# Re-timing the attention steps: softmax division, query/key normalisation and gated-FFN filler moved to other places in the hand-written order

A Trainium2 kernel in Tile, reviewed for correctness before it was run.

## The reference

~~~python
import numpy as np
import jax
import jax.numpy as jnp
def _softmax(x, axis=-1):
    return jax.nn.softmax(x, axis=axis)
def _gelu(x):
    return jax.nn.gelu(x, approximate=True)
def _silu(x):
    return jax.nn.silu(x)
def _sigmoid(x):
    return jax.nn.sigmoid(x)
def _layernorm(x, axis=-1, eps=1e-05):
    m = jnp.mean(x, axis=axis, keepdims=True)
    v = jnp.var(x, axis=axis, keepdims=True)
    return (x - m) / jnp.sqrt(v + eps)
def _scatter_add(tgt, idx, src, axis=0):
    return tgt.at[idx].add(src)
def _segment_sum(src, seg, n):
    return jax.ops.segment_sum(src, seg, n)
kernel_name = 'mk_seq_postln_d1_jaxref_r8_eced0c'
def setup_inputs(seed: int=0):
    np.random.seed(seed)
    _w = jnp.asarray
    def _L0_attn_setup():
        import jax, jax.numpy as jnp
        import numpy as np
        import math
        B, S, DM = (1, 256, 512)
        H, HKV, HD = (32, 8, 128)
        EPS = 1e-06
        NEG_INF = -1e+30
        def _alibi_slopes(n_heads: int) -> np.ndarray:
            start = 2 ** (-2 ** (-(math.log2(n_heads) - 3)))
            return np.array([start * start ** i for i in range(n_heads)], dtype=np.float32)
        def _rmsnorm(t, w):
            tf = t.astype(jnp.float32)
            inv = jax.lax.rsqrt(jnp.mean(tf * tf, axis=-1, keepdims=True) + EPS)
            return (tf * inv * w).astype(t.dtype)
        key = jax.random.key(seed)
        ks = jax.random.split(key, 5)
        std = 0.02
        return {'x': jax.random.normal(ks[0], (B, S, DM), dtype=jnp.float32), 'Wq': jax.random.normal(ks[1], (H * HD, DM), dtype=jnp.float32) * std, 'Wk': jax.random.normal(ks[2], (HKV * HD, DM), dtype=jnp.float32) * std, 'Wv': jax.random.normal(ks[3], (HKV * HD, DM), dtype=jnp.float32) * std, 'Wo': jax.random.normal(ks[4], (H * HD, DM), dtype=jnp.float32).T * (std / math.sqrt(2 * 32)), 'q_norm_w': jnp.ones((HD,), dtype=jnp.float32), 'k_norm_w': jnp.ones((HD,), dtype=jnp.float32)}
    _L0_attn_in = _L0_attn_setup()
    def _L0_ffn_setup():
        import jax, jax.numpy as jnp
        import numpy as np
        D_MODEL = 512
        D_FF = 1376
        def _dequant_linear(x, w_int, scale):
            return jnp.einsum('bsd,fd->bsf', x, w_int.astype(x.dtype)) * scale
        key = jax.random.key(seed)
        ks = jax.random.split(key, 7)
        x = jax.random.normal(ks[0], (2, 256, D_MODEL), dtype=jnp.float32)
        gate_w = jax.random.randint(ks[1], (D_FF, D_MODEL), -127, 127, dtype=jnp.int32)
        up_w = jax.random.randint(ks[2], (D_FF, D_MODEL), -127, 127, dtype=jnp.int32)
        down_w = jax.random.randint(ks[3], (D_MODEL, D_FF), -127, 127, dtype=jnp.int32)
        gate_s = jax.random.uniform(ks[4], (D_FF,), dtype=jnp.float32) * 0.01 + 0.001
        up_s = jax.random.uniform(ks[5], (D_FF,), dtype=jnp.float32) * 0.01 + 0.001
        down_s = jax.random.uniform(ks[6], (D_MODEL,), dtype=jnp.float32) * 0.01 + 0.001
        return {'x': x, 'gate_w': gate_w, 'gate_s': gate_s, 'up_w': up_w, 'up_s': up_s, 'down_w': down_w, 'down_s': down_s}
    _L0_ffn_in = _L0_ffn_setup()
    _d = {'L0_attn_x': _L0_attn_in['x'], 'L0_attn_Wq': _L0_attn_in['Wq'], 'L0_attn_Wk': _L0_attn_in['Wk'], 'L0_attn_Wv': _L0_attn_in['Wv'], 'L0_attn_Wo': _L0_attn_in['Wo'], 'L0_attn_q_norm_w': _L0_attn_in['q_norm_w'], 'L0_attn_k_norm_w': _L0_attn_in['k_norm_w'], 'L0_ffn_gate_w': _L0_ffn_in['gate_w'], 'L0_ffn_gate_s': _L0_ffn_in['gate_s'], 'L0_ffn_up_w': _L0_ffn_in['up_w'], 'L0_ffn_up_s': _L0_ffn_in['up_s'], 'L0_ffn_down_w': _L0_ffn_in['down_w'], 'L0_ffn_down_s': _L0_ffn_in['down_s']}
    _x0 = _d['L0_attn_x']
    _d['L0_attn_x'] = jax.random.normal(jax.random.fold_in(jax.random.key(seed), 1), (2, 512, 512), dtype=_x0.dtype)
    del _x0
    return _d
def reference(L0_attn_x, L0_attn_Wq, L0_attn_Wk, L0_attn_Wv, L0_attn_Wo, L0_attn_q_norm_w, L0_attn_k_norm_w, L0_ffn_gate_w, L0_ffn_gate_s, L0_ffn_up_w, L0_ffn_up_s, L0_ffn_down_w, L0_ffn_down_s):
    def _L0_attn_ref(x, Wq, Wk, Wv, Wo, q_norm_w, k_norm_w):
        import jax, jax.numpy as jnp
        import numpy as np
        import math
        B, S, DM = (1, 256, 512)
        H, HKV, HD = (32, 8, 128)
        EPS = 1e-06
        NEG_INF = -1e+30
        def _alibi_slopes(n_heads: int) -> np.ndarray:
            start = 2 ** (-2 ** (-(math.log2(n_heads) - 3)))
            return np.array([start * start ** i for i in range(n_heads)], dtype=np.float32)
        def _rmsnorm(t, w):
            tf = t.astype(jnp.float32)
            inv = jax.lax.rsqrt(jnp.mean(tf * tf, axis=-1, keepdims=True) + EPS)
            return (tf * inv * w).astype(t.dtype)
        b, s, _ = x.shape
        G = H // HKV
        q = (x @ Wq.T).reshape(b, s, H, HD).transpose(0, 2, 1, 3)
        k = (x @ Wk.T).reshape(b, s, HKV, HD).transpose(0, 2, 1, 3)
        v = (x @ Wv.T).reshape(b, s, HKV, HD).transpose(0, 2, 1, 3)
        q = _rmsnorm(q, q_norm_w)
        k = _rmsnorm(k, k_norm_w)
        qg = q.reshape(b, HKV, G, s, HD)
        scores = jnp.einsum('bkgqd,bksd->bkgqs', qg, k) / math.sqrt(HD)
        slopes = jnp.asarray(_alibi_slopes(H)).reshape(HKV, G)
        pos = jnp.arange(s, dtype=jnp.float32)
        rel = pos[None, :] - pos[:, None]
        bias = jnp.where(rel > 0, NEG_INF, slopes[:, :, None, None] * rel)
        attn = jax.nn.softmax(scores + bias[None], axis=-1)
        out = jnp.einsum('bkgqs,bksd->bkgqd', attn, v)
        out = out.reshape(b, H, s, HD).transpose(0, 2, 1, 3).reshape(b, s, H * HD)
        return out @ Wo.T
    def _L0_ffn_ref(x, gate_w, gate_s, up_w, up_s, down_w, down_s):
        import jax, jax.numpy as jnp
        import numpy as np
        D_MODEL = 512
        D_FF = 1376
        def _dequant_linear(x, w_int, scale):
            return jnp.einsum('bsd,fd->bsf', x, w_int.astype(x.dtype)) * scale
        gate = jax.nn.silu(_dequant_linear(x, gate_w, gate_s))
        up = _dequant_linear(x, up_w, up_s)
        h = gate * up
        return _dequant_linear(h, down_w, down_s)
    x = L0_attn_x
    x = _layernorm(x + _L0_attn_ref(x, L0_attn_Wq, L0_attn_Wk, L0_attn_Wv, L0_attn_Wo, L0_attn_q_norm_w, L0_attn_k_norm_w), axis=-1)
    x = _layernorm(x + _L0_ffn_ref(x, L0_ffn_gate_w, L0_ffn_gate_s, L0_ffn_up_w, L0_ffn_up_s, L0_ffn_down_w, L0_ffn_down_s), axis=-1)
    return x
_drawn_inputs = setup_inputs
def setup_inputs(seed=0):
    import zlib
    import numpy as np
    out = dict(_drawn_inputs(seed))
    spreads = {'L0_attn_q_norm_w': (1.0, 0.2), 'L0_attn_k_norm_w': (1.0, 0.2)}
    factors = {}
    for name, (base, spread) in spreads.items():
        noise = np.random.default_rng([zlib.crc32(name.encode()), seed]).standard_normal(out[name].shape)
        drawn = base * np.exp(spread * noise) if base else spread * noise
        out[name] = jnp.asarray(drawn.astype(out[name].dtype))
    for name, factor in factors.items():
        out[name] = (out[name] * factor).astype(out[name].dtype)
    return out
~~~

## The kernel before

This version passed the check below.

~~~python
import math
from contextlib import ExitStack
import concourse.bass as bass
import concourse.tile as tile
from concourse import mybir
from concourse.bass import ts
from concourse.masks import make_identity
from concourse._compat import with_exitstack
F32 = mybir.dt.float32
I32 = mybir.dt.int32
AF = mybir.ActivationFunctionType
ALU = mybir.AluOpType
AX = mybir.AxisListType
ENG = mybir.EngineType
P = 128
B, S, DM = 2, 512, 512
H, HKV, HD = 32, 8, 128
G = H // HKV
DFF = 1376
T = B * S
NT = T // P
NTB = S // P
NK = DM // P
NF = -(-DFF // P)
Q = 32
NQ = P // Q
RMS_EPS = 1e-6
LN_EPS = 1e-5
NEG_INF = -1e30
MAX_INIT = 3e38
LEAD = 3
_START = 2 ** (-(2 ** (-(math.log2(H) - 3))))
SLOPES = [_START * _START**i for i in range(H)]
MM = 512 * 4 / 2.4e3
TR = 0.107
def merge(main, fill):
    total_m = sum(c for c, _ in main) or 1.0
    total_f = sum(c for c, _ in fill) or 1.0
    i = j = 0
    dm = df = 0.0
    while i < len(main) or j < len(fill):
        if j >= len(fill) or (i < len(main) and dm / total_m <= df / total_f):
            c, f = main[i]
            i += 1
            dm += c
        else:
            c, f = fill[j]
            j += 1
            df += c
        f()
@with_exitstack
def post_ln_block(
    ctx: ExitStack,
    tc: tile.TileContext,
    x: bass.AP,
    xt: bass.AP,
    wqt: bass.AP,
    wkt: bass.AP,
    wvt: bass.AP,
    wot: bass.AP,
    qnw: bass.AP,
    knw: bass.AP,
    gwt: bass.AP,
    gs: bass.AP,
    uwt: bass.AP,
    us: bass.AP,
    dwt: bass.AP,
    ds: bass.AP,
    out: bass.AP,
):
    nc = tc.nc
    PSUM = bass.MemoryType.PSUM
    ctx.enter_context(
        tc.manual_schedule(engines={ENG.PE, ENG.DVE, ENG.Activation, ENG.Pool, ENG.SP})
    )
    const = ctx.enter_context(tc.tile_pool(name="const", bufs=1))
    small = ctx.enter_context(tc.tile_pool(name="small", bufs=4))
    wst = ctx.enter_context(tc.tile_pool(name="wst", bufs=2))
    act = ctx.enter_context(tc.tile_pool(name="act", bufs=2))
    ps_mm = ctx.enter_context(tc.tile_pool(name="ps_mm", bufs=2, space=PSUM))
    ps_s = ctx.enter_context(tc.tile_pool(name="ps_s", bufs=2, space=PSUM))
    ps_t = ctx.enter_context(tc.tile_pool(name="ps_t", bufs=2, space=PSUM))
    ps_o = ctx.enter_context(tc.tile_pool(name="ps_o", bufs=2, space=PSUM))
    y = const.tile([P, NT, DM], F32, tag="y", name="y")
    xts = ctx.enter_context(tc.tile_pool(name="xts", bufs=B))
    xT = [xts.tile([P, NK, S], F32, tag="xT", name=f"xT_{b}") for b in range(B)]
    x1T = {}
    hT = {0: const.tile([P, NF, S], F32, tag="hT", name="hT_0")}
    gs_sb = const.tile([P, NF], F32, tag="gs", name="gs_sb")
    us_sb = const.tile([P, NF], F32, tag="us", name="us_sb")
    ds_sb = const.tile([P, DM], F32, tag="ds", name="ds_sb")
    ident = const.tile([P, P], F32, tag="ident", name="ident")
    nhalf = const.tile([P, G + 1], F32, tag="nhalf", name="nhalf")
    rel = const.tile([P, S], F32, tag="rel", name="rel")
    def rsqrt(dst, src, n):
        nc.gpsimd.tensor_tensor(dst, src, nhalf[:, :n], ALU.pow)
    def layernorm(dst, src, name):
        stats = small.tile([P, 6], F32, tag="stats", name=f"stats_{name}")
        nc.vector.bn_stats(stats, src)
        mv = small.tile([P, 2], F32, tag="mv", name=f"mv_{name}")
        nc.vector.bn_aggr(mv, stats)
        ve = small.tile([P, 1], F32, tag="ve", name=f"ve_{name}")
        nc.vector.tensor_scalar_add(ve, mv[:, 1:2], LN_EPS)
        rstd = small.tile([P, 1], F32, tag="rstd", name=f"rstd_{name}")
        rsqrt(rstd, ve, 1)
        nc.vector.tensor_scalar(dst, src, mv[:, 0:1], rstd, ALU.subtract, ALU.mult)
    def ffn_up(fc, b):
        f0, fw = fc * P, min(P, DFF - fc * P)
        got = {}
        pieces = []
        def load():
            for name, src in (("g", gwt), ("u", uwt)):
                wi = wst.tile([P, NK, P], I32, tag=f"w{name}i", name=f"w{name}i_{fc}_{b}")
                nc.sync.dma_start(
                    wi[:, :, :fw], src[:, f0 : f0 + fw].rearrange("(kc p) f -> p kc f", p=P)
                )
                wf = wst.tile([P, NK, P], F32, tag=f"w{name}f", name=f"w{name}f_{fc}_{b}")
                nc.gpsimd.tensor_copy(wf[:, :, :fw], wi[:, :, :fw])
                got[name] = wf
        def mm(name, kc):
            if kc == 0:
                got["p" + name] = ps_mm.tile([P, S], F32, tag="mm", name=f"p{name}_{fc}_{b}")
            nc.tensor.matmul(
                got["p" + name][:fw, :],
                lhsT=got[name][:, kc, :fw],
                rhs=x1T[b][:, kc, :],
                start=(kc == 0),
                stop=(kc == NK - 1),
            )
            if kc < NK - 1:
                return
            if name == "g":
                pg = got["pg"]
                gcol = gs_sb[:fw, fc : fc + 1]
                sg = act.tile([P, S], F32, tag="sg", name=f"sg_{fc}_{b}")
                got["sg"] = sg
                nc.scalar.activation(sg[:fw, :], pg[:fw, :], AF.Sigmoid, scale=gcol)
                nc.vector.scalar_tensor_tensor(
                    sg[:fw, :], pg[:fw, :], gcol, sg[:fw, :], ALU.mult, ALU.mult
                )
            else:
                ucol = us_sb[:fw, fc : fc + 1]
                nc.vector.scalar_tensor_tensor(
                    hT[b][:fw, fc, :],
                    got["pu"][:fw, :],
                    ucol,
                    got["sg"][:fw, :],
                    ALU.mult,
                    ALU.mult,
                )
        for name in ("g", "u"):
            for kc in range(NK):
                pieces.append((MM, lambda name=name, kc=kc: mm(name, kc)))
        return load, pieces
    def norm1(t):
        layernorm(y[:, t, :], y[:, t, :], f"a{t}")
    def x1_transpose(t):
        pt = ps_t.tile([P, NK, P], F32, tag="pt", name=f"ptx_{t}")
        for kc in range(NK):
            nc.tensor.transpose(pt[:, kc, :], y[:, t, ts(kc, P)], ident)
        b, i = divmod(t, NTB)
        if i == 0:
            x1T[b] = xts.tile([P, NK, S], F32, tag="xT", name=f"x1T_{b}")
        nc.vector.tensor_copy(x1T[b][:, :, ts(i, P)], pt)
    ups = [(fc, b) for b in range(B) for fc in range(NF)]
    loaded = {}
    def load_up(n):
        if n < len(ups):
            load, pieces = ffn_up(*ups[n])
            load()
            loaded[n] = pieces
    next_up = 0
    queue = []
    def up_pieces(budget):
        nonlocal next_up, queue
        got, spent = [], 0.0
        while spent < budget:
            if not queue:
                queue = loaded.pop(next_up)
                n = next_up
                next_up += 1
                c0, f0 = queue[0]
                def first(f0=f0, n=n):
                    load_up(n + 2)
                    f0()
                queue[0] = (c0, first)
            got.append(queue.pop(0))
            spent += got[-1][0]
        return got
    with ExitStack() as att:
        xp = att.enter_context(tc.tile_pool(name="xp", bufs=1))
        wpool = att.enter_context(tc.tile_pool(name="wpool", bufs=2))
        kvp = att.enter_context(tc.tile_pool(name="kvp", bufs=4))
        qp = att.enter_context(tc.tile_pool(name="qp", bufs=LEAD + 2))
        soft = att.enter_context(tc.tile_pool(name="soft", bufs=2))
        tmp = att.enter_context(tc.tile_pool(name="tmp", bufs=2))
        qw = xp.tile([P, 1], F32, tag="qw", name="qw")
        kw = xp.tile([P, 1], F32, tag="kw", name="kw")
        w_q, w_kv, w_o, bias = {}, {}, {}, {}
        def load_q(g, split):
            wq = wpool.tile([P, NK, G * HD], F32, tag="wq", name=f"wq_{g}")
            w_q[g] = wq
            src = wqt[:, ts(g, G * HD)].rearrange("(kc p) c -> p kc c", p=P)
            if split:
                for kc in range(NK):
                    nc.sync.dma_start(wq[:, kc, :], src[:, kc, :])
                    nc.sync.dma_start(xT[0][:, kc, :], xt[ts(kc, P), :S])
            else:
                nc.sync.dma_start(wq, src)
        def load_kv(g):
            wkv = wpool.tile([P, NK, 2 * HD], F32, tag="wkv", name=f"wkv_{g}")
            w_kv[g] = wkv
            for j, src in enumerate((wkt, wvt)):
                nc.sync.dma_start(
                    wkv[:, :, ts(j, HD)],
                    src[:, ts(g, HD)].rearrange("(kc p) c -> p kc c", p=P),
                )
        def load_o(g):
            wo = wpool.tile([P, G, DM], F32, tag="wo", name=f"wo_{g}")
            w_o[g] = wo
            nc.sync.dma_start(wo, wot[ts(g, G * HD), :].rearrange("(h p) c -> p h c", p=P))
        units = [(g, b, i) for g in range(HKV - 2) for b in range(B) for i in range(NTB)]
        units += [(g, b, i) for b in range(B) for g in (HKV - 2, HKV - 1) for i in range(NTB)]
        NU = len(units)
        load_q(0, True)
        load_kv(0)
        nc.sync.dma_start(qw, qnw)
        nc.sync.dma_start(kw, knw)
        for kc in range(NK):
            nc.sync.dma_start(xT[1][:, kc, :], xt[ts(kc, P), S:])
        load_o(0)
        nc.sync.dma_start(y, x.rearrange("(t p) c -> p t c", p=P))
        load_q(1, False)
        load_kv(1)
        load_o(1)
        nc.sync.dma_start(gs_sb, gs)
        nc.sync.dma_start(us_sb, us)
        nc.sync.dma_start(ds_sb, ds.to_broadcast([P, DM]))
        make_identity(nc, ident)
        nc.gpsimd.memset(nhalf, -0.5)
        for h in range(G):
            nc.gpsimd.iota(
                rel[ts(h, Q), :],
                pattern=[[1, S]],
                base=-(S - Q),
                channel_multiplier=-1,
                allow_small_or_imprecise_dtypes=True,
            )
            nc.gpsimd.affine_select(
                out=rel[ts(h, Q), :],
                in_=rel[ts(h, Q), :],
                compare_op=ALU.is_ge,
                fill=NEG_INF,
                base=S - Q,
                pattern=[[-1, S]],
                channel_multiplier=1,
            )
        pr_of = []
        for i in range(NTB):
            pr = xp.tile([P, NQ, (i + 1) * P], F32, tag=f"pr{i}", name=f"pr{i}")
            nc.vector.memset(pr, 0.0)
            pr_of.append(pr)
        nc.vector.tensor_scalar_mul(qw, qw, 1.0 / math.sqrt(HD))
        def make_bias(g):
            bg = soft.tile([P, S], F32, tag="bias", name=f"bias_{g}")
            for h in range(G):
                nc.gpsimd.tensor_scalar(
                    bg[ts(h, Q), :], rel[ts(h, Q), :], SLOPES[g * G + h], 1.0, ALU.mult, ALU.mult
                )
            bias[g] = bg
        make_bias(0)
        tiles, qTs, ns, prs, prTs, pos, aTs = {}, {}, {}, {}, {}, {}, {}
        def project(u, home=(ps_mm, "mm")):
            g, b, i = u
            t = b * NTB + i
            key = f"{g}_{t}"
            ps = {}
            def mm(name, kc):
                w = w_q[g] if name == "pq" else w_kv[g]
                if kc == 0:
                    ps[name] = home[0].tile([P, w.shape[2]], F32, tag=home[1], name=f"{name}_{key}")
                nc.tensor.matmul(
                    ps[name],
                    lhsT=xT[b][:, kc, ts(i, P)],
                    rhs=w[:, kc, :],
                    start=(kc == 0),
                    stop=(kc == NK - 1),
                )
                if kc < NK - 1:
                    return
                if name == "pq":
                    ps["sq"] = tmp.tile([P, G + 1, HD], F32, tag="sq", name=f"sq_{key}")
                    nc.scalar.activation(
                        ps["sq"][:, :G, :], ps["pq"].rearrange("p (h d) -> p h d", h=G), AF.Square
                    )
                else:
                    finish()
            def finish():
                pq = ps["pq"].rearrange("p (h d) -> p h d", h=G)
                pkv = ps["pkv"].rearrange("p (h d) -> p h d", h=2)
                sq = ps["sq"]
                if i == 0:
                    tiles[g, b] = (
                        kvp.tile([P, S], F32, tag="kT", name=f"kT_{g}_{b}"),
                        kvp.tile([P, NTB, HD], F32, tag="v", name=f"v_{g}_{b}"),
                    )
                nc.scalar.activation(sq[:, G, :], pkv[:, 0, :], AF.Square)
                nc.scalar.copy(tiles[g, b][1][:, i, :], pkv[:, 1, :])
                ms = small.tile([P, G + 1], F32, tag="ms", name=f"ms_{key}")
                nc.vector.tensor_reduce(ms, sq, AX.X, ALU.add)
                nc.vector.tensor_scalar(ms, ms, 1.0 / HD, RMS_EPS, ALU.mult, ALU.add)
                inv = small.tile([P, G + 1], F32, tag="inv", name=f"inv_{key}")
                rsqrt(inv, ms, G + 1)
                n = tmp.tile([P, G + 1, HD], F32, tag="n", name=f"n_{key}")
                ps["inv"], ps["n"] = inv, n
                ns[u] = ps
            pieces = [(MM, lambda kc=kc: mm("pq", kc)) for kc in range(NK)]
            pieces += [(MM / 2, lambda kc=kc: mm("pkv", kc)) for kc in range(NK)]
            return pieces
        def normalize_qk(u):
            g, b, i = u
            ps = ns[u]
            pq = ps["pq"].rearrange("p (h d) -> p h d", h=G)
            pkv = ps["pkv"].rearrange("p (h d) -> p h d", h=2)
            n, inv = ps["n"], ps["inv"]
            nc.vector.tensor_tensor(
                n[:, :G, :], pq, inv[:, :G].unsqueeze(2).to_broadcast([P, G, HD]), ALU.mult
            )
            nc.vector.tensor_scalar_mul(n[:, G, :], pkv[:, 0, :], inv[:, G : G + 1])
        def transpose_qk(u):
            g, b, i = u
            n = ns.pop(u)["n"]
            kT = tiles[g, b][0]
            ptq = ps_t.tile([P, G, P], F32, tag="pt", name=f"ptq_{g}_{b}_{i}")
            for h in range(G):
                nc.tensor.transpose(ptq[:, h, :], n[:, h, :], ident)
            qT = qp.tile([P, NQ, G, Q], F32, tag="qT", name=f"qT_{g}_{b}_{i}")
            qTs[u] = qT
            nc.scalar.activation(
                qT,
                ptq.rearrange("p h (a r) -> p a h r", a=NQ),
                AF.Copy,
                scale=qw,
            )
            ptk = ps_t.tile([P, P], F32, tag="pt", name=f"ptk_{g}_{b}_{i}")
            nc.tensor.transpose(ptk, n[:, G, :], ident)
            nc.vector.tensor_scalar_mul(kT[:, ts(i, P)], ptk, kw)
        def scores(u):
            g, b, i = u
            key = f"{g}_{b}_{i}"
            got = {}
            def tile_of(a):
                w = i * P + (a + 1) * Q
                if a == 0:
                    got["nmax"] = small.tile([P, NQ], F32, tag="nmax", name=f"nmax_{key}")
                    got["den"] = small.tile([P, NQ], F32, tag="den", name=f"den_{key}")
                sc = ps_s.tile([P, S], F32, tag="sc", name=f"sc_{key}_{a}")
                nc.tensor.matmul(
                    sc[:, :w],
                    lhsT=qTs[u][:, a, :, :],
                    rhs=tiles[g, b][0][:, :w],
                    start=True,
                    stop=True,
                )
                row = pr_of[i][:, a, :w]
                nc.vector.tensor_tensor_reduce(
                    out=row,
                    in0=sc[:, :w],
                    in1=bias[g][:, S - w :],
                    scale=-1.0,
                    scalar=MAX_INIT,
                    op0=ALU.add,
                    op1=ALU.min,
                    accum_out=got["nmax"][:, a : a + 1],
                )
                nc.scalar.activation(
                    row,
                    row,
                    AF.Exp,
                    bias=got["nmax"][:, a : a + 1],
                    scale=-1.0,
                    accum_out=got["den"][:, a : a + 1],
                )
                if a == NQ - 1:
                    rden = small.tile([P, NQ], F32, tag="rden", name=f"rden_{key}")
                    nc.vector.reciprocal(rden, got["den"])
                    for c in range(NQ):
                        wc = i * P + (c + 1) * Q
                        rc = pr_of[i][:, c, :wc]
                        nc.gpsimd.tensor_scalar(
                            rc, rc, rden[:, c : c + 1], 1.0, ALU.mult, ALU.mult
                        )
                    qTs.pop(u)
            cost = [max(2 * TR, (i * P + (a + 1) * Q) / S * MM) for a in range(NQ)]
            return [(cost[a], lambda a=a: tile_of(a)) for a in range(NQ)]
        def transposes(u):
            g, b, i = u
            key = f"{g}_{b}_{i}"
            def block(j):
                prT = soft.tile([P, S], F32, tag="prT", name=f"prT_{key}_{j}", bufs=NTB + 1)
                prTs[u, j] = prT
                pt = ps_t.tile([P, S], F32, tag="pt", name=f"pt_{key}_{j}")
                for a in range(NQ):
                    nc.tensor.transpose(pt[:, ts(a, P)], pr_of[i][:, a, ts(j, P)], ident)
                if j % 2 == 0:
                    nc.scalar.copy(prT, pt)
                else:
                    nc.vector.tensor_copy(prT, pt)
            return [(4 * TR, lambda j=j: block(j)) for j in range(i + 1)]
        def values(u):
            g, b, i = u
            def block(j):
                if j == 0:
                    pos[u] = ps_o.tile([P, S], F32, tag="po", name=f"pa_{g}_{b}_{i}")
                nc.tensor.matmul(
                    pos[u],
                    lhsT=tiles[g, b][1][:, j, :],
                    rhs=prTs.pop((u, j)),
                    start=(j == 0),
                    stop=(j == i),
                )
                if j == i:
                    aT = soft.tile([P, G, P], F32, tag="aT", name=f"aT_{g}_{b}_{i}")
                    aTs[u] = aT
                    nc.scalar.copy(
                        aT.rearrange("p h (a r) -> p a h r", a=NQ),
                        pos.pop(u).rearrange("p (a h r) -> p a h r", a=NQ, h=G),
                    )
            return [(MM, lambda j=j: block(j)) for j in range(i + 1)]
        def project_out(u):
            g, b, i = u
            t = b * NTB + i
            got = {}
            def mm(h):
                if h == 0:
                    got["po"] = ps_o.tile([P, DM], F32, tag="po", name=f"po_{g}_{t}")
                nc.tensor.matmul(
                    got["po"],
                    lhsT=aTs[u][:, h, :],
                    rhs=w_o[g][:, h, :],
                    start=(h == 0),
                    stop=(h == G - 1),
                )
                if h == G - 1:
                    nc.vector.tensor_tensor(y[:, t, :], y[:, t, :], got["po"], ALU.add)
                    aTs.pop(u)
            return [(MM, lambda h=h: mm(h)) for h in range(G)]
        def run(pieces):
            for _, f in pieces:
                f()
        def qk_pieces(u):
            return [(0.0, lambda: normalize_qk(u)), (5 * TR, lambda: transpose_qk(u))]
        homes = [(ps_mm, "mm"), (ps_s, "sc"), (ps_o, "po")]
        for n in range(LEAD):
            run(project(units[n], homes[n]))
            if n > 0:
                run(qk_pieces(units[n - 1]))
        started = {}
        for s in range(NU + 2):
            main, fill = [], []
            cur = units[s] if s < NU else None
            prev = units[s - 1] if 0 < s <= NU else None
            old = units[s - 2] if 1 < s else None
            ahead = units[s + LEAD] if s + LEAD < NU else None
            before = units[s + LEAD - 1] if s + LEAD - 1 < NU else None
            if cur is not None:
                g, b, i = cur
                if b == 0 and i == 0 and g + 1 < HKV:
                    make_bias(g + 1)
            if ahead is not None and ahead[1] == 0 and ahead[2] == 0 and ahead[0] > 1:
                load_q(ahead[0], False)
                load_kv(ahead[0])
            if old is not None and old[1] == 0 and old[2] == 0 and old[0] > 1:
                load_o(old[0])
            sc = scores(cur) if cur is not None else []
            tr = transposes(prev) if prev is not None else []
            va = values(prev) if prev is not None else []
            while sc or tr:
                if sc:
                    main.append(sc.pop(0))
                if tr:
                    main.append(tr.pop(0))
            main += va
            if old is not None:
                fill += project_out(old)
            if before is not None:
                fill += qk_pieces(before)
            if ahead is not None:
                fill += project(ahead)
            if s >= 3:
                done = units[s - 3]
                if done[0] == HKV - 1:
                    t = done[1] * NTB + done[2]
                    norm1(t)
                    fill += [(4 * TR, lambda t=t: x1_transpose(t))]
            if s == NU - 6:
                load_up(0)
                load_up(1)
            if ahead is None and s >= NU - 2:
                fill += up_pieces(6.0)
            merge(main, fill)
        norm1(NT - 1)
    ffn = ctx.enter_context(tc.tile_pool(name="ffn", bufs=1))
    hT[1] = ffn.tile([P, NF, S], F32, tag="hT1", name="hT_1")
    wd = ffn.tile([P, NF, DM], F32, tag="wd", name="wd")
    run(up_pieces(3.0))
    x1_transpose(NT - 1)
    down = 0
    while next_up < len(ups):
        run(up_pieces(2 * NK * MM))
        if down < NF:
            fc = down
            down += 1
            fw = min(P, DFF - fc * P)
            wi = ffn.tile([P, DM], I32, tag="wdi", name=f"wdi_{fc}", bufs=2)
            nc.sync.dma_start(wi[:fw, :], dwt[fc * P : fc * P + fw, :])
            nc.gpsimd.tensor_copy(wd[:fw, fc, :], wi[:fw, :])
    run(queue)
    for t in range(NT):
        b, i = divmod(t, NTB)
        po = ps_o.tile([P, DM], F32, tag="po", name=f"pd_{t}")
        for fc in range(NF):
            fw = min(P, DFF - fc * P)
            nc.tensor.matmul(
                po,
                lhsT=hT[b][:fw, fc, ts(i, P)],
                rhs=wd[:fw, fc, :],
                start=(fc == 0),
                stop=(fc == NF - 1),
            )
        z = ffn.tile([P, DM], F32, tag="z", name=f"z_{t}", bufs=2)
        nc.vector.tensor_tensor(z, po, ds_sb, ALU.mult)
        nc.gpsimd.tensor_add(z, z, y[:, t, :])
        o = ffn.tile([P, DM], F32, tag="o", name=f"o_{t}", bufs=2)
        layernorm(o, z, f"b{t}")
        nc.sync.dma_start(out[ts(t, P), :], o)
def kernel(**inputs):
    import numpy as np
    import concourse.bacc as bacc
    from concourse.bass_utils import run_bass_kernel_spmd
    a = {k: np.asarray(v) for k, v in inputs.items()}
    x = a["L0_attn_x"].reshape(T, DM)
    def columns(v):
        padded = np.zeros(NF * P, v.dtype)
        padded[:DFF] = v
        return padded.reshape(NF, P).T
    laid_out = {
        "x": x,
        "xt": x.T,
        "wqt": a["L0_attn_Wq"].T,
        "wkt": a["L0_attn_Wk"].T,
        "wvt": a["L0_attn_Wv"].T,
        "wot": a["L0_attn_Wo"].T,
        "qnw": a["L0_attn_q_norm_w"].reshape(HD, 1),
        "knw": a["L0_attn_k_norm_w"].reshape(HD, 1),
        "gwt": a["L0_ffn_gate_w"].T,
        "gs": columns(a["L0_ffn_gate_s"]),
        "uwt": a["L0_ffn_up_w"].T,
        "us": columns(a["L0_ffn_up_s"]),
        "dwt": a["L0_ffn_down_w"].T,
        "ds": a["L0_ffn_down_s"].reshape(1, DM),
    }
    nc = bacc.Bacc("TRN2", target_bir_lowering=False, num_devices=1)
    arrays, args = {}, []
    for name, v in laid_out.items():
        v = np.ascontiguousarray(v)
        arrays[f"in_{name}_dram"] = v
        args.append(
            nc.dram_tensor(
                f"in_{name}_dram", v.shape, mybir.dt.from_np(v.dtype), kind="ExternalInput"
            ).ap()
        )
    args.append(nc.dram_tensor("out_dram", (T, DM), F32, kind="ExternalOutput").ap())
    with tile.TileContext(nc) as tc:
        post_ln_block(tc, *args)
    r = run_bass_kernel_spmd(nc, [arrays], core_ids=[0])
    return r.results[0]["out_dram"].reshape(B, S, DM)
~~~

## The change

The change smooths the software pipeline of the attention loop. The softmax division becomes its own piece, placed after the first value matmul. Query/key normalisation and transposes now run in the same step as their projection, with output-projection matmuls covering the latency. Ties in `merge` now go to the filler work. One step near the end gets four extra FFN matmuls up front, so that TensorE has work while the last probabilities are being divided.

~~~diff
--- before.py
+++ after.py
@@ -38,9 +38,9 @@
     total_f = sum(c for c, _ in fill) or 1.0
     i = j = 0
     dm = df = 0.0
     while i < len(main) or j < len(fill):
-        if j >= len(fill) or (i < len(main) and dm / total_m <= df / total_f):
+        if j >= len(fill) or (i < len(main) and dm / total_m < df / total_f):
             c, f = main[i]
             i += 1
             dm += c
         else:
@@ -381,19 +381,18 @@
                     scale=-1.0,
                     accum_out=got["den"][:, a : a + 1],
                 )
                 if a == NQ - 1:
-                    rden = small.tile([P, NQ], F32, tag="rden", name=f"rden_{key}")
-                    nc.vector.reciprocal(rden, got["den"])
-                    for c in range(NQ):
-                        wc = i * P + (c + 1) * Q
-                        rc = pr_of[i][:, c, :wc]
-                        nc.gpsimd.tensor_scalar(
-                            rc, rc, rden[:, c : c + 1], 1.0, ALU.mult, ALU.mult
-                        )
                     qTs.pop(u)
+            def divide():
+                rden = small.tile([P, NQ], F32, tag="rden", name=f"rden_{key}")
+                nc.vector.reciprocal(rden, got["den"])
+                for c in range(NQ):
+                    wc = i * P + (c + 1) * Q
+                    rc = pr_of[i][:, c, :wc]
+                    nc.gpsimd.tensor_scalar(rc, rc, rden[:, c : c + 1], 1.0, ALU.mult, ALU.mult)
             cost = [max(2 * TR, (i * P + (a + 1) * Q) / S * MM) for a in range(NQ)]
-            return [(cost[a], lambda a=a: tile_of(a)) for a in range(NQ)]
+            return [(cost[a], lambda a=a: tile_of(a)) for a in range(NQ)], (0.0, divide)
         def transposes(u):
             g, b, i = u
             key = f"{g}_{b}_{i}"
             def block(j):
@@ -454,16 +453,16 @@
         for n in range(LEAD):
             run(project(units[n], homes[n]))
             if n > 0:
                 run(qk_pieces(units[n - 1]))
+        run(qk_pieces(units[LEAD - 1])[:1])
         started = {}
         for s in range(NU + 2):
             main, fill = [], []
             cur = units[s] if s < NU else None
             prev = units[s - 1] if 0 < s <= NU else None
             old = units[s - 2] if 1 < s else None
             ahead = units[s + LEAD] if s + LEAD < NU else None
-            before = units[s + LEAD - 1] if s + LEAD - 1 < NU else None
             if cur is not None:
                 g, b, i = cur
                 if b == 0 and i == 0 and g + 1 < HKV:
                     make_bias(g + 1)
@@ -471,23 +470,37 @@
                 load_q(ahead[0], False)
                 load_kv(ahead[0])
             if old is not None and old[1] == 0 and old[2] == 0 and old[0] > 1:
                 load_o(old[0])
-            sc = scores(cur) if cur is not None else []
+            if s == 0:
+                main.append((0.0, lambda: None))
+                fill.append(qk_pieces(units[LEAD - 1])[1])
+            sc, divide = scores(cur) if cur is not None else ([], None)
             tr = transposes(prev) if prev is not None else []
             va = values(prev) if prev is not None else []
             while sc or tr:
                 if sc:
                     main.append(sc.pop(0))
                 if tr:
                     main.append(tr.pop(0))
-            main += va
-            if old is not None:
-                fill += project_out(old)
-            if before is not None:
-                fill += qk_pieces(before)
+            main += va[:1]
+            if divide is not None:
+                main.append(divide)
+            main += va[1:]
+            if s == NU:
+                fill += up_pieces(3.0)
             if ahead is not None:
                 fill += project(ahead)
+            if old is not None:
+                out_p = project_out(old)
+                fill += out_p[:2]
+                if ahead is not None:
+                    fill.append(qk_pieces(ahead)[0])
+                fill += out_p[2:]
+            elif ahead is not None:
+                fill.append(qk_pieces(ahead)[0])
+            if ahead is not None:
+                fill.append(qk_pieces(ahead)[1])
             if s >= 3:
                 done = units[s - 3]
                 if done[0] == HKV - 1:
                     t = done[1] * NTB + done[2]
~~~

## The check

The check is the build for the chip, then a run in the instruction-level simulator with its race detector on. The run must end, and the outputs must be finite and agree with the reference within bounds. The ways it can end:

A. it passes
B. a data race: two accesses to the same memory (SBUF, PSUM or DRAM) that nothing orders, a PSUM bank conflict among them
C. a semaphore race: a wait that different increments can meet, or an increment or clear that is not ordered with a wait and can change what the wait sees
D. deadlock or hang: instructions wait on each other for ever, whether the build finds the cycle, the simulator stops, or the run times out
E. NaN or inf turns up in an output or on the way
F. wrong values: finite, but they differ from the reference by more than the check allows
G. a read of memory that was never written or still holds another tile's data, or an access out of bounds
H. the build refuses the kernel: no space, an operand or instruction that the hardware rules do not allow, or a check of the builder such as low-precision accumulation
I. the chip stops the program with an error

## The review, before the run

All five engines are under `tc.manual_schedule(...)`, so each runs its instructions as written. A wait on earlier-written work is harmless. The danger is a slot taken before the old tile's last reader has been written, so every rotating tag was checked for that.

**Attention buffers, found safe.**
- `qT`: units s to s+3 are alive in step s, four of `LEAD + 2` = 5 slots.
- `n`: u2 is normalised in the prologue and transposed at s = 0 before u3 is normalised. Two slots suffice.
- `mm` PSUM: `normalize_qk(ahead)` follows `project(ahead)` in the same fill, so both banks are free for the next projection. The prologue's `sc` and `po` banks are drained before the loop.
- `po`: one value tile and one projection tile per step, two banks. All pools together use 8 banks.
- `prT`: at most four of five, consumed within the step. `aT`: two live, two slots.
- `kT`/`v`: four slots, a new pair every four units. kT columns are written before the scores that read them.
- `pr_of[i]`: `divide` comes in step s, the transposes come in step s+1, and reuse comes four units later.
- `den`, `rden`, `inv`: four slots each. `divide` follows all four `tile_of` calls in `main`.
- Bias: the slot being replaced was last read a step earlier.
- Shapes, scales and formulas do not change. `<` in `merge` still terminates and keeps the order within each list.

**FFN weights, the place that deserves the least trust.** `wst` has two slots per tag. `first` calls `load_up(n + 2)` before the matmuls of up n. So the Pool copy into `wuf` of n+2 waits for u matmuls of n that are written later. Pool stalls there, and everything behind it stalls too. This is safe only if PE can reach those matmuls without needing later Pool work.

MM = 0.853, so `up_pieces(6.0)` yields 8 pieces, exactly one whole up. Before the change, steps NU-2 to NU+1 ran ups 0, 1, 2 and 3 whole, so every Pool stall ended within its step.

Now `if s == NU: fill += up_pieces(3.0)` adds 4 pieces, and the alignment is lost:
- Step NU-2: up 0, with `load_up(2)`. Step NU-1: up 1, with `load_up(3)`.
- Step NU: g of up 2 (with `load_up(4)`), then the output projection and an x1 transpose, then u of up 2 and g of up 3. The first piece of up 3 calls `load_up(5)`.
- Step NU+1: u of up 3, then g of up 4.

The `load_up(4)` stall is harmless. The rsqrt for that step's x1 transpose was written before the merge, and u of up 2 is in the same step.

`load_up(5)` is different. Its second Pool copy, `nc.gpsimd.tensor_copy(wf[:, :, :fw], wi[:, :, :fw])` for u, needs the slot of up 3's u weights. Those four matmuls belong to step NU+1.

At s = NU+1, `done = units[NU-2]` is (7, 1, 2), so t = 6. `norm1(t)` is written before the merge, and its `rsqrt` is `nc.gpsimd.tensor_tensor(..., ALU.pow)`, on Pool behind the stalled copy. `main` is empty, so PE runs the fill in order: four output-projection matmuls, `x1_transpose(6)`, and only then u of up 3.

The cycle is:
1. PE at `x1_transpose(6)` waits for DVE to write `y[:, 6, :]`.
2. DVE waits for `rstd` from Pool.
3. Pool's rsqrt sits behind the copy into up 5's u weights.
4. That copy waits for up 3's u matmuls, which are behind `x1_transpose(6)` on PE.

A third `wuf` slot or whole ups per step would break the cycle; nothing in the code does. `loaded` holds 2, 3 and 4 when each is popped, so no Python error comes first. The cycle is over a tile slot, so the build should report it. The remaining doubt is whether Pool order is strict under manual scheduling; if Pool could hoist the rsqrt, the kernel would pass.

Chances: A 8%, B 1%, C 1%, D 86%, E 0.5%, F 1%, G 1%, H 1%, I 0.5%.
Forecast: D.

## The result

The version deadlocked.

~~~text
DeadlockException: Deadlock detected!
Tile wuf_5_0_5900 (needed by I-5901, InstTensorCopy from kernel.py::118) is waiting for a slot of tag 'wuf' of pool 'wst' (bufs=2); all of that tag's slots are held by wuf_3_0_5780, wuf_4_0_5834.
Tile wui_7_0_5992 (needed by I-5993, InstDMACopy from kernel.py::114) is waiting for a slot of tag 'wui' of pool 'wst' (bufs=2); all of that tag's slots are held by wui_5_0_5898, wui_6_0_5944.
If the tiles on a line above must be live at the same time, raise bufs= for their tag or give some of them another tag.
  line 587, in kernel: with tile.TileContext(nc) as tc:
~~~

## The repair

A later version passed the same check. Against the failing version:

~~~diff
--- before.py
+++ after.py
@@ -179,11 +179,11 @@
                 queue = loaded.pop(next_up)
                 n = next_up
                 next_up += 1
-                c0, f0 = queue[0]
-                def first(f0=f0, n=n):
+                c0, f0 = queue[-1]
+                def last(f0=f0, n=n):
+                    f0()
                     load_up(n + 2)
-                    f0()
-                queue[0] = (c0, first)
+                queue[-1] = (c0, last)
             got.append(queue.pop(0))
             spent += got[-1][0]
         return got
~~~

## Why

**The lines.** In the failing version, `first` runs `load_up(n + 2)` and then `f0()`. The loads for up n+2 are therefore written before any matmul of up n. `wst` has `bufs=2`, so the Pool copy into `wuf` of n+2 needs the slot of up n's u weights. It waits on matmuls that come later in the code. The earlier version passed with this forward wait. The added line `if s == NU: fill += up_pieces(3.0)` made the wait cross a step boundary.

**The count.** MM is 0.853, so `up_pieces(6.0)` takes 8 pieces, one whole up, and `up_pieces(3.0)` takes 4. NU is 64. Before the change, steps NU-2 to NU+1 held ups 0 to 3, one whole up each. After the change:
- Step NU holds all of up 2, then the g half of up 3.
- Step NU+1 holds the u half of up 3, then the g half of up 4.

`load_up(5)` sits in the first piece of up 3, so it is written in step NU.

**The cycle, in code order.** NF is 11, so up 5 is `(5, 0)` and its u tile is `wuf_5_0`.
1. Step NU: the Pool copy into `wuf_5_0` is written. Its slot is that of `wuf_3_0`, whose readers are not yet written.
2. Step NU+1, before `merge`: `norm1(6)` is written. Its `rsqrt` goes to Pool, behind that copy, and DVE waits for `rstd` before it writes `y[:, 6, :]`.
3. Step NU+1, in the fill: four output-projection matmuls, then `x1_transpose(6)`, which needs `y[:, 6, :]` on PE.
4. After that on PE: the u matmuls of up 3, the last readers of `wuf_3_0`.

Pool waits for item 4, PE stands at item 3, and item 3 waits for the `rsqrt` behind item 1.

**The message fits.** It lists `wuf_5_0` waiting while `wuf_3_0` and `wuf_4_0` hold the slots. No g tag is listed. That agrees with the g matmuls of up 3 having been reached in step NU, which frees the g slot for up 5. The second line is a consequence: `wui_5_0` cannot be released until the stuck copy reads it, so the DMA into `wui_7_0` finds its two slots held by `wui_5_0` and `wui_6_0`.

**The repair.** `queue[-1]`, and `last` with `f0()` ahead of `load_up(n + 2)`, move the loads behind the final u matmul of up n. Every reader of the slot being taken is then written earlier than the copy that takes it, so the slot wait points only backwards. For this slot wait it no longer matters where a step cuts an up. `load_up(5)` now falls in step NU+1, behind the `rsqrt` of `norm1(6)` and behind the u matmuls of up 3. This cures the ordering; it does not silence the check, since no check or buffer count changes. Ups are still loaded in time: the last piece of up 2 runs in step NU, and up 4 is first popped in step NU+1. The whole shown diff is this move, and the `s == NU` filler stays.

**Not part of the fault.** The `<` in `merge` plays no part: in step NU+1 `main` is empty, and `merge` never reorders the fill within itself. The separate `divide` piece and the moved `qk_pieces` touch neither `wst` nor this Pool wait.

**Not settled.** The message names tiles, slots and the waiting instructions, but not the PE and DVE waits; those are counted from the code. A third `wuf` slot, or dropping the `s == NU` line, should also break this cycle; the third slot was not run. The cost of the later load is not shown.

## On a chip

The deadlock was found when the kernel was built, so there was no program to load. If the same engine orders were issued with waits for the slots, the engines would be expected to stop for ever: the Trainium skill's page "Debugging Trainium Hangs" names an unsatisfiable set of dependencies or semaphore waits as a cause of kernel hangs, and the cycle itself rests on the code (not run on a chip).

## The review in hindsight

The review was right in letter and in mechanism. The deciding step was to count pieces per step: "Now `if s == NU: fill += up_pieces(3.0)` adds 4 pieces, and the alignment is lost". It then placed `load_up(5)` in step NU and the u matmuls of up 3 in step NU+1, behind `x1_transpose(6)`. The tool names the same waiter, `wuf_5_0`, and the same slot holder, `wuf_3_0`.

It also explained why the `load_up(4)` stall is harmless, by setting the place of the `rsqrt` against the copy. That comparison separates the fatal wait from the ones that the passing version already had.

Its stated doubt, whether Pool order is strict under manual scheduling, was answered by the result, which agrees with strict order. It did not predict the second line of the message, which only follows from the first. The two cures it named differ from the repair; both would remove this cycle by the same count, but the third slot was not run.

## What to carry to other kernels

When a change re-slices filler work among the steps of a hand-ordered pipeline, recount where each prefetch is written relative to the last readers of the slot it will take. A load into a rotating slot that is written before those readers is a forward wait, and it deadlocks if anything that those readers must wait for, directly or through the order of their engine, needs later work from the stalled engine. Writing the prefetch after the last reader makes the slot wait point backwards wherever the steps cut the work.
